# A change to a kernel

A Trainium2 kernel in raw Bass. Each change is traced through the code before it is run; then its result is given, and at the end why.

## The kernel

This version passes the check below. Parts that the changes do not touch are left out, as marked.

~~~python
import concourse.bass as bass
from concourse import mybir
from contextlib import ExitStack
F32 = mybir.dt.float32
F32R = mybir.dt.float32r
I32 = mybir.dt.int32
ALU = mybir.AluOpType
ACT = mybir.ActivationFunctionType
AX = mybir.AxisListType
P = 128
N = 2048
D = 256
TILES = N // P
DC = D // P
# ... lines 15 to 17 left out
HELD = 12
REST = TILES - HELD
XT_PARTS = ((0, 2), (2, 4), (4, 8), (8, 12), (12, 16))
NORM_GROUPS = ((0, 4), (4, 8), (8, 12), (12, 14), (14, 16))
# ... lines 22 to 33 left out
def active(t, lag, count=TILES):
    return not isinstance(t, int) or lag <= t < count + lag
def wait(eng, sem, value):
    if not isinstance(value, int) or value > 0:
        eng.wait_ge(sem, value)
# ... lines 39 to 53 left out
def f32(ap):
    return ap.bitcast(F32)
def build(nc, x, xT, adj, adjT, adj_diag, w0, wqT, bq, wkT, bk, wvT, bv, hwk, hwq, hwv, hwvT, hwo, hwo_rows,
          ident_in, out):
    with ExitStack() as ctx:
        def sb(name, shape, dt=F32):
            return ctx.enter_context(nc.sbuf_tensor(name, shape, dt))
# ... lines 61 to 63 left out
        with nc.sbuf_tensor("XT_low", [P, N], F32) as heads, \
                nc.sbuf_tensor("wv_hi", [P, DC, D + 2], F32R) as wv_hi, \
                nc.sbuf_tensor("wv_lo", [P, DC, D + 2], F32R) as wv_lo:
            pass
        XT = sb("XT", [P, DC, N])
        opA_hi = sb("opA_hi", [P, TILES, D], F32R)
        opA_lo = sb("opA_lo", [P, TILES, D], F32R)
        X2 = sb("X2", [P, TILES, D])
        incidences = sb("incidences", [P, 2, N])
        m_hi = sb("m_hi", [P, DC, D], F32R)
        m_lo = sb("m_lo", [P, DC, D], F32R)
        keyT_hi = sb("keyT_hi", [P, DC, N], F32R)
        keyT_lo = sb("keyT_lo", [P, DC, N], F32R)
        with nc.sbuf_tensor("column_pairs", [P, 2, HELD, 2, P], F32) as column_pairs:
            pass
        raw = sb("raw", [P, 2, N])
# ... lines 80 to 85 stand in the diff
        wvT_sb = sb("wvT_sb", [P, DC, D])
        bq_sb = sb("bq_sb", [P, DC])
        bk_sb = sb("bk_sb", [P, DC])
        bv_sb = sb("bv_sb", [P, D])
        wvo_sb = sb("wvo_sb", [P, DC, D])
        ident = sb("ident", [P, P])
        ones = sb("ones", [P, P])
        deg_count = sb("deg_count", [P, 2, TILES])
        deg, count = deg_count[:, 0, :], deg_count[:, 1, :]
        with nc.sbuf_tensor("sign_out", [P, N], mybir.dt.bfloat16) as sign_out:
            pass
# ... lines 97 to 120 left out
        flag_int = sb("flag_int", [1, 1], I32)
        ysum = sb("ysum", [P, 2, D])
        xn = sb("xn", [P, 2, D])
        stats = sb("stats", [P, 2, 6])
        mv = sb("mv", [P, 2, 2])
        veps = sb("veps", [P, 2, 1])
        rstd = sb("rstd", [P, 2, 1])
        stats0 = sb("stats0", [P, TILES, 6])
        mv0 = sb("mv0", [P, TILES, 2])
        veps0 = sb("veps0", [P, TILES])
        rstd0 = sb("rstd0", [P, TILES])
# ... lines 132 to 137 stand in the diff
        nmax = sb("nmax", [P, 2, 1])
        wsum = sb("wsum", [P, 2, 1])
        rsum = sb("rsum", [P, 1])
        y3 = vf
        diag_rc = qf
        stats3 = sb("stats3", [P, 6])
        mv3 = sb("mv3", [P, 2])
        veps3 = sb("veps3", [P, 1])
        rstd3 = sb("rstd3", [P, 1])
        out_tile = sb("out_tile", [P, 2, D])
        wq_rows, wk_rows = out_tile, xT_tile[:, :, :, :].rearrange("p a c q -> p a (c q)")
        psum = ctx.enter_context(nc.psum_tensor("psum", [P, 8, BLK], F32))
        wide = psum[:, 0:CHUNKS, :]
        bank = [psum[:, CHUNKS + i, :] for i in range(4)]
# ... lines 152 to 160 left out
        branch = [ysum[:, 0, :], ysum[:, 1, :], xn[:, 0, :], xn[:, 1, :]]
# ... lines 162 to 169 left out
        wq_rows_out, wk_rows_out = (wide[:, k, :].rearrange("p (k d) -> p k d", k=DC) for k in (2, 3))
# ... lines 171 to 174 left out
        xT_out2 = bank[3][:, D:2 * D].rearrange("p (c q) -> p c q", c=DC)
        attended = bank[2][:, 0:D]
        mixed = bank[2][:, D:2 * D]
# ... lines 178 to 183 left out
        row_summed, row_counted = sem("row_summed"), sem("row_counted")
        ident_added, col_hi, col_lo, col_used = (sem(n) for n in ("ident_added", "col_hi", "col_lo", "col_used"))
        first_hi, first_lo = sem("first_hi"), sem("first_lo")
        rest_ident, rest_hi, rest_lo = (sem(n) for n in ("rest_ident", "rest_hi", "rest_lo"))
        dve_held, pe_held = sem("dve_held"), sem("pe_held")
        consts = sem("consts")
        xw_done, wvo_ps, wvo_ready = sem("xw_done"), sem("wvo_ps"), sem("wvo_ready")
        norms_done, degree_step, flag_step = sem("norms_done"), sem("degree_step"), sem("flag_step")
        deg1_done, dinv_done, rcount_done = sem("deg1_done"), sem("dinv_done"), sem("rcount_done")
        z_hi, z_lo, totals_done = sem("z_hi"), sem("z_lo"), sem("totals_done")
# ... lines 194 to 204 stand in the diff
                        "added stats mv veps rstd normed stored0 stored1 zeroed")
        head_wq, head_wk, head_wv = (stage[:, 0, k * DC * KD:(k + 1) * DC * KD].rearrange("p (c k) -> p c k", c=DC)
                                     for k in range(3))
        head_wo = stage[0:KD, 1, 0:D]
        head_key_hi, head_key_lo = keyT_hi[0:KD, 0, :], keyT_lo[0:KD, 0, :]
        head_value_hi, head_value_lo = opA_hi[:, :, 0:KD], opA_lo[:, :, 0:KD]
        head_qf, head_q_hi, head_q_lo = qf[0:KD, 0, :], q_hi[0:KD, 0, 0:P], q_lo[0:KD, 0, 0:P]
        head_key_out = wide[0:KD, :, :]
        head_value_out = [bank[2 + k][:, :].rearrange("p (t k) -> p t k", t=TILES // 2) for k in range(2)]
        head_q_out = bank[3][0:KD, 0:P]
# ... lines 215 to 237 left out
        def score_order(u):
            return (0, 2, 1, 3) if isinstance(u, int) and u == 0 else range(CHUNKS)
        def mixed_out(u):
            return mixed_late.get(u, mixed) if isinstance(u, int) else mixed
        def next_pair(t, s):
            return t + 1 if s == 1 and active(t, 1, TILES - 2) else None
# ... lines 244 to 247 left out
        def _(sp):
            def rows(j):
                wait(sp, row_summed, j - 3)
                wait(sp, row_counted, j - 3)
# ... lines 252 to 254 left out
            def column_pair(p):
                wait(sp, col_lo, 2 * (p - 1))
# ... lines 257 to 259 left out
            def transposed_rows(k):
                cols = slice(XT_PARTS[k][0] * P, XT_PARTS[k][1] * P)
                sp.dma_start(XT[:, :, cols], xT[:, :, cols]).then_inc(xT_in[k], 16)
# ... lines 263 to 269 left out
            rows(0)
            first_columns(0)
            sp.wait_ge(row_in[0], 16)
            rows(1)
            first_columns(1)
            transposed_rows(1)
            for p in range(1, TILES // 2):
                rows(2 * p)
                column_pair(p)
                rows(2 * p + 1)
# ... lines 280 to 292 left out
            def blocks1(t, s):
                if isinstance(t, int) and t < 2:
                    sp.wait_ge(col_lo, TILES)
                wait(sp, L1["inc"], (t - 1) * 2)
                wait(sp, L1["signs"], t - 1)
                sp.dma_start(raw[:, s, :], adjT[tile_cols(t), :]).then_inc(L1[f"in{s}"], 16)
            over_tiles(sp, blocks1)
            def attention(t, s):
                if active(t, 4):
# ... lines 302 to 304 left out
                if active(t, 0):
                    if isinstance(t, int) and t < 2:
                        sp.wait_ge(L1["inc"], (TILES - 1 + t) * 2)
                        sp.wait_ge(L1["signs"], TILES - 1 + t)
                    wait(sp, L2["tr_ps"], (t - 1) * CHUNKS)
# ... lines 310 to 332 left out
        def _(pool):
# ... lines 334 to 358 left out
            def norm_scale(L, t, s):
                pool.wait_ge(L["mv"], t + 1)
                nc.gpsimd.tensor_tensor(veps[:, s, :], mv[:, s, 1:2], ln_eps, ALU.add).then_inc(L["veps"], 1)
                pool.wait_ge(L["veps"], t + 1)
                nc.gpsimd.tensor_tensor(rstd[:, s, :], veps[:, s, :], minus_half[:, 0:1], ALU.pow)\
                    .then_inc(L["rstd"], 1)
            def keep_rows(L, t, s):
                pool.wait_ge(L["xn"], t + 1)
                if L is L1:
                    nc.gpsimd.tensor_tensor(X2[:, t, :], xn[:, s, :], bv_sb[:, :], ALU.add).then_inc(L["rows"], 1)
                else:
                    nc.gpsimd.tensor_copy(X[:, t, :], xn[:, s, :]).then_inc(L["rows"], 1)
            def group_scale(g):
                lo, hi = NORM_GROUPS[g]
                part = slice(lo, hi)
                mean, var = (mv0[:, part, k:k + 1].rearrange("p t o -> p (t o)") for k in range(2))
                pool.wait_ge(L0["mv"], hi)
# ... lines 376 to 391 left out
            def step1(t, s):
                if active(t, 0):
# ... lines 394 to 396 left out
            over_tiles(pool, step1)
            def step2(t, s):
                if active(t, 0):
                    norm_scale(L2, t, s)
                    keep_rows(L2, t, s)
                if active(t, 1):
                    u = t - 1
                    pool.wait_ge(L2["mv3"], u + 1)
                    nc.gpsimd.tensor_tensor(veps3[:, :], mv3[:, 1:2], ln_eps, ALU.add)\
                        .then_inc(L2["veps3"], 1)
                    pool.wait_ge(L2["veps3"], u + 1)
# ... lines 408 to 414 stand in the diff
                with pool.Fori(0, TILES) as t:
                    pool.wait_ge(G["mv"], t + 1)
                    nc.gpsimd.tensor_tensor(veps3[:, :], mv3[:, 1:2], ln_eps, ALU.add).then_inc(G["veps"], 1)
                    pool.wait_ge(G["veps"], t + 1)
                    nc.gpsimd.tensor_tensor(rstd3[:, :], veps3[:, :], minus_half[:, 0:1], ALU.pow)\
                        .then_inc(G["rstd"], 1)
        @block.scalar
        def _(act):
            act.dma_start(ident[:, :], ident_in).then_inc(ident_in_sem, 16)
            act.dma_start(w0_sb[:, :, :], w0).then_inc(w0_in, 16)
            act.dma_start(XT[:, :, 0:XT_PARTS[0][1] * P], xT[:, :, 0:XT_PARTS[0][1] * P]).then_inc(xT_in[0], 16)
            act.wait_ge(consts, 5)
            nc.scalar.activation(below_one[:, :], ones[:, 0:1], ACT.Copy, scale=-(1.0 - 2.0 ** -24)).then_inc(consts, 1)
            act.wait_ge(consts, 6)
            def degree(j):
                act.wait_ge(row_in[j % 4], loaded(j, j % 4, 4))
                wait(act, row_summed, j)
                nc.scalar.activation(sign_out[:, :], row_slot[j % 4], ACT.Copy,
                                     accum_out=deg[:, j:j + 1]).then_inc(row_summed, 1)
            def columns_hi(j):
# ... lines 435 to 437 left out
                wait(act, col_used, j - 1)
                nc.scalar.activation(split_block(keyT_hi, j), column_block(j), ACT.Copy).then_inc(col_hi, 1)
            def first_columns_hi(half):
# ... lines 441 to 444 left out
                nc.scalar.activation(split_block(keyT_hi, 0)[:, tiles, :], column_block(0)[:, tiles, :], ACT.Copy)\
                    .then_inc(first_hi if half == 0 else col_hi, 1)
            def operand_hi(j):
                act.wait_ge(dinv_done, j + 1)
                act.wait_ge(xw_done, j + 1)
                nc.scalar.activation(opA_hi[:, j, :], xw_out[j % 2], ACT.Copy, scale=dinv[:, j:j + 1]).then_inc(z_hi, 1)
            def rest_split_hi(r):
# ... lines 452 to 456 left out
                nc.scalar.activation(whole_hi[r], row_slot[r], ACT.Copy).then_inc(rest_hi, 1)
            def head_diagonal(t, s):
                wait(act, L1["rc_ps"], t - 1)
                nc.scalar.activation(diag_rc[:, s, :], ident[:, :], ACT.Copy, scale=rcount[:, bass.ds(t, 1)])\
# ... lines 461 to 471 left out
            def weight_norms():
                act.wait_ge(L1["signs"], TILES - 1)
                act.wait_ge(stage_qk_in, 32)
                for s in range(2):
                    wait(act, norms_done, s)
# ... lines 477 to 479 left out
            def relu(u):
                act.wait_ge(L0["acc"], u // 2 * 2 + 2 if u < HELD else u + 1)
                wait(act, L0["y"], u - 3)
                nc.scalar.activation(branch[u % 4], acc0[u], ACT.Relu, scale=dinv[:, u:u + 1]).then_inc(L0["relu"], 1)
            def norm_group(g):
                act.wait_ge(L0["scale"], 4 * g + 4)
                for u in range(*NORM_GROUPS[g]):
                    nc.scalar.activation(X[:, u, :], X[:, u, :], ACT.Identity, bias=shift0[:, u:u + 1],
                                         scale=rstd0[:, u:u + 1]).then_inc(L0["xn"], 1)
            rest_split_hi(0)
            rest_split_hi(1)
            for u in range(6):
                relu(u)
            rest_split_hi(2)
            relu(6)
            relu(7)
            norm_group(0)
            relu(8)
            rest_split_hi(3)
# ... lines 499 to 505 stand in the diff
                head_diagonal(k, k)
            relu(HELD)
            relu(HELD + 1)
            norm_group(2)
            act.wait_ge(F["m_ps"], 1)
            nc.scalar.activation(fold_columns[:, 0:7], fold_columns_out[:, 0:7], ACT.Copy).then_inc(F["columns"], 1)
            relu(HELD + 2)
            norm_group(3)
            relu(HELD + 3)
            norm_group(4)
            act.wait_ge(w_in, 16 * len(later_weights))
            def fold_hi():
                act.wait_ge(F["columns"], 1)
                nc.scalar.activation(m_hi[:, :, :], m_out, ACT.Copy, scale=ATT_SCALE / 2).then_inc(F["hi"], 1)
                nc.scalar.activation(wv_hi[:, :, 0:D], wvT_sb[:, :, :], ACT.Copy).then_inc(F["hi"], 1)
                nc.scalar.activation(wv_hi[:, :, D:D + 2], fold_columns[:, 0:4].rearrange("p (c k) -> p c k", c=DC),
                                     ACT.Copy).then_inc(F["hi"], 1)
                nc.scalar.activation(q_bias[:, :], fold_columns[:, 4:6], ACT.Copy, scale=ATT_SCALE / 2)\
                    .then_inc(F["columns"], 1)
                nc.scalar.activation(row_bias[:, :], fold_columns[:, 6:7], ACT.Copy).then_inc(F["columns"], 1)
            fold_hi()
            def queries_hi(t, o, q_ps):
                act.wait_ge(L2["q_ps"], t + o + 1)
                wait(act, L2["scores"], t * CHUNKS)
                nc.scalar.activation(q_hi[:, o, :], q_ps, ACT.Identity, bias=q_bias[:, o:o + 1])\
                    .then_inc(L2["q_hi"], 1)
            def step1(t, s):
                for q in range(CHUNKS):
                    if q == 1 and isinstance(t, int) and t == TILES + 1:
                        for o in range(DC):
                            queries_hi(0, o, q_first[o])
                    if q == 1 and active(t, 0):
                        act.wait_ge(L1[f"in{s}"], loaded(t, s))
                        wait(act, L1["signs"], t)
                        nc.scalar.activation(sign_out[:, :], raw[:, s, :], ACT.Sign, bias=below_one[:, :],
                                             accum_out=signs[:, bass.ds(t, 1)]).then_inc(L1["signs"], 1)
                    if q == 1 and active(t, 0, TILES - 2):
                        head_diagonal(t + 2, s)
                    if q == 2 and active(t, 3):
                        w = t - 3
                        act.wait_ge(L1["value_ps"], w + 1)
                        nc.scalar.activation(opA_hi[:, w, :], value_out[:, 0:D], ACT.Copy).then_inc(L1["value_hi"], 1)
                        nc.scalar.activation(row_part[:, bass.ds(w, 1)], value_out[:, D:D + 1], ACT.Identity,
                                             bias=row_bias[:, :]).then_inc(L1["row_part"], 1)
                    if q == 3 and active(t, 2):
                        v = t - 2
                        act.wait_ge(L1["xT_ps"], v + 1)
                        wait(act, L1["value_ps"], v - 1)
                        nc.scalar.activation(keyT_hi[:, :, tile_cols(v)], xT_out1, ACT.Copy).then_inc(L1["key_hi"], 1)
                if isinstance(t, int) and t == 3:
                    act.wait_ge(wvo_ps, DC)
                    for c in range(DC):
                        nc.scalar.activation(wvo_sb[:, c, :], wvo_out[c], ACT.Copy).then_inc(wvo_ready, 1)
                    act.wait_ge(wvo_ready, DC)
                    for k, src in ((0, hwq), (1, hwk)):
# ... lines 561 to 566 stand in the diff
                wait(act, L2["attended"], (u - 1) * CHUNKS + q + 1)
                nc.scalar.activation(part_hi[:, q, :], bank[q % 2][:, :], ACT.Copy).then_inc(L2["w_hi"], 1)
            def step2(t, s):
                pair = next_pair(t, s)
                last = isinstance(t, int) and t == TILES
                if active(t, 1):
                    for q in range(CHUNKS if last else CHUNKS - 1):
                        weights_hi(t - 1, q)
                if active(t, 2):
                    u = t - 2
# ... lines 577 to 582 stand in the diff
                if pair is not None:
                    queries_hi(pair, 0, q_out)
                if active(t, 0):
                    act.wait_ge(L2["nmax"], t + 1)
                    wait(act, L2["rsum"], t - 1)
                    nc.scalar.activation(raw[:, s, :], raw[:, s, :], ACT.Exp, bias=nmax[:, s, :],
                                         accum_out=wsum[:, s, :]).then_inc(L2["exp"], 1)
                if pair is not None:
                    queries_hi(pair, 1, q_out)
            over_tiles(act, step2, lag=2, peel=4, tail=2)
            with act.If(needed(act)):
                def head_operands(h):
                    act.wait_ge(G["key_ps"], h + 1)
                    nc.scalar.activation(head_key_hi, head_key_out, ACT.Copy).then_inc(G["key_hi"], 1)
                    act.wait_ge(G["value_ps"], h + 1)
                    for k in range(2):
                        nc.scalar.activation(head_value_hi[:, k * TILES // 2:(k + 1) * TILES // 2, :],
                                             head_value_out[k], ACT.Copy).then_inc(G["value_hi"], 1)
                def tile(n, t):
                    act.wait_ge(G["qf"], n + 1)
                    nc.scalar.activation(head_q_hi, head_qf, ACT.Copy).then_inc(G["q_hi"], 1)
# ... lines 604 to 606 left out
                    for q in range(CHUNKS):
                        act.wait_ge(G["tr_ps"], n * CHUNKS + q + 1)
                        nc.scalar.activation(part_hi[:, q, :], bank[q % 2][:, :], ACT.Copy).then_inc(G["w_hi"], 1)
                    act.wait_ge(G["head_t_ps"], n + 1)
                    nc.scalar.activation(head_T, head_T_out, ACT.Copy).then_inc(G["head_t"], 1)
                heads_and_tiles(act, head_operands, tile)
        @block.vector
        def _(dve):
            def degree(j):
                dve.wait_ge(row_in[j % 4], loaded(j, j % 4, 4))
                wait(dve, row_counted, j)
                nc.vector.tensor_scalar(part_lo[:, :, :].rearrange("p q n -> p (q n)"), row_slot[j % 4], 0.0, 0.0,
                                        ALU.is_gt, ALU.add, accum_out=count[:, j:j + 1]).then_inc(row_counted, 1)
            def columns_lo(j):
                dve.wait_ge(col_hi, j + 1)
                nc.vector.tensor_tensor(split_block(keyT_lo, j), column_block(j), f32(split_block(keyT_hi, j)),
                                        ALU.subtract).then_inc(col_lo, 1)
            def first_columns_lo(half):
                dve.wait_ge(first_hi if half == 0 else col_hi, 1)
                tiles = slice(half * HELD // 2, (half + 1) * HELD // 2)
                nc.vector.tensor_tensor(split_block(keyT_lo, 0)[:, tiles, :], column_block(0)[:, tiles, :],
                                        f32(split_block(keyT_hi, 0)[:, tiles, :]), ALU.subtract)\
                    .then_inc(first_lo if half == 0 else col_lo, 1)
            def operand_lo(j):
                dve.wait_ge(z_hi, j + 1)
                nc.vector.scalar_tensor_tensor(opA_lo[:, j, :], xw_out[j % 2], dinv[:, j:j + 1], f32(opA_hi[:, j, :]),
                                               ALU.mult, ALU.subtract).then_inc(z_lo, 1)
# ... lines 634 to 637 left out
            def rest_split_lo(r):
# ... lines 639 to 641 left out
                nc.vector.tensor_tensor(whole_lo[r], row_slot[r], f32(whole_hi[r]), ALU.subtract).then_inc(rest_lo, 1)
# ... lines 643 to 655 left out
            def statistics(L, u, b):
                dve.wait_ge(L["y"], u + 1)
                nc.vector.bn_stats(stats[:, b, :], ysum[:, b, :]).then_inc(L["stats"], 1)
                dve.wait_ge(L["stats"], u + 1)
                wait(dve, L["rstd"], u - 1)
                own_instruction(dve, dve_held)
                nc.vector.bn_aggr(mv[:, b, :], stats[:, b, :]).then_inc(L["mv"], 1)
            def norm(L, u, b):
                dve.wait_ge(L["rstd"], u + 1)
                wait(dve, L["rows"], u - 1)
                nc.vector.tensor_scalar(xn[:, b, :], ysum[:, b, :], mv[:, b, 0:1], rstd[:, b, :],
                                        ALU.subtract, ALU.mult).then_inc(L["xn"], 1)
# ... lines 668 to 686 left out
            def sum_and_statistics(u):
# ... lines 688 to 692 left out
                nc.vector.bn_stats(stats0[:, u, :], X[:, u, :]).then_inc(L0["stats"], 1)
                dve.wait_ge(L0["stats"], u + 1)
                nc.vector.bn_aggr(mv0[:, u, :], stats0[:, u, :]).then_inc(L0["mv"], 1)
            rest_add_ident(1)
            rest_split_lo(0)
            rest_split_lo(1)
            for u in range(4):
                sum_and_statistics(u)
            rest_add_ident(2)
            for u in range(4, 6):
                sum_and_statistics(u)
            rest_add_ident(3)
            rest_split_lo(2)
# ... lines 706 to 712 stand in the diff
            incidence_degrees()
            for u in range(HELD, HELD + 2):
                sum_and_statistics(u)
            incidence(0, 0, 0)
            sum_and_statistics(HELD + 2)
            incidence(0, 0, 1)
            sum_and_statistics(HELD + 3)
            dve.wait_ge(w_in, 16 * len(later_weights))
            def full_edges():
                dve.wait_ge(L1["signs"], TILES)
# ... lines 723 to 730 left out
                nc.vector.tensor_tensor(signs[:, :], signs[:, :], diag_sign[:, :], ALU.subtract).then_inc(flag_step, 1)
# ... lines 732 to 742 left out
            def queries_lo(t, o, q_ps):
                dve.wait_ge(L2["q_hi"], t + o + 1)
                nc.vector.scalar_tensor_tensor(q_lo[:, o, :], q_ps, q_bias[:, o:o + 1], f32(q_hi[:, o, :]),
                                               ALU.add, ALU.subtract).then_inc(L2["q_lo"], 1)
            def values_fold_lo():
                dve.wait_ge(F["hi"], 3)
                dve.wait_ge(F["columns"], 3)
                nc.vector.tensor_tensor(wv_lo[:, :, 0:D], wvT_sb[:, :, :], f32(wv_hi[:, :, 0:D]), ALU.subtract)\
                    .then_inc(F["lo"], 1)
                nc.vector.tensor_tensor(wv_lo[:, :, D:D + 2], fold_columns[:, 0:4].rearrange("p (c k) -> p c k", c=DC),
                                        f32(wv_hi[:, :, D:D + 2]), ALU.subtract).then_inc(F["lo"], 1)
            def queries_fold_lo():
                nc.vector.scalar_tensor_tensor(m_lo[:, :, :], m_out, ATT_SCALE / 2, f32(m_hi[:, :, :]),
                                               ALU.mult, ALU.subtract).then_inc(F["lo"], 1)
            def step1(t, s):
                if isinstance(t, int) and t == 2:
                    values_fold_lo()
                if isinstance(t, int) and t == TILES + 1:
                    dve.wait_ge(L2["q_hi"], DC)
# ... lines 762 to 767 stand in the diff
                        mask_scores(0, 0, n, chunk)
                if active(t, 0) and not (isinstance(t, int) and t == 0):
                    incidence(t, s, 0)
                if active(t, 2):
                    wait(dve, L1["xT_ps"], t - 3)
                    norm(L1, t - 2, s)
                if active(t, 0) and not (isinstance(t, int) and t == 0):
                    incidence(t, s, 1)
                if isinstance(t, int) and t == 3:
                    queries_fold_lo()
                if active(t, 2):
                    v = t - 2
                    dve.wait_ge(L1["key_hi"], v + 1)
                    nc.vector.tensor_tensor(keyT_lo[:, :, tile_cols(v)], xT_out1, f32(keyT_hi[:, :, tile_cols(v)]),
                                            ALU.subtract).then_inc(L1["key_lo"], 1)
                if active(t, 3):
# ... lines 784 to 786 left out
                    nc.vector.tensor_tensor(opA_lo[:, w, :], value_out[:, 0:D], f32(opA_hi[:, w, :]), ALU.subtract)\
                        .then_inc(L1["value_lo"], 1)
                if active(t, 1):
# ... lines 790 to 804 left out
                dve.wait_ge(flag_step, 9)
                nc.vector.tensor_tensor(flag_int[0:1, :], flag[0:1, 0:1], flag[0:1, 5:6], ALU.add)\
                    .then_inc(flag_step, 1)
            def weights_lo(u, q):
                dve.wait_ge(L2["w_hi"], u * CHUNKS + q + 1)
                nc.vector.tensor_tensor(part_lo[:, q, :], bank[q % 2][:, :], f32(part_hi[:, q, :]),
                                        ALU.subtract).then_inc(L2["w_lo"], 1)
            def layer2_sum(u, b):
                dve.wait_ge(L2["attended"], (u + 1) * CHUNKS)
                dve.wait_ge(L2["exp"], u + 1)
                nc.vector.reciprocal(rsum[:, :], wsum[:, b, :]).then_inc(L2["rsum"], 1)
# ... lines 816 to 821 stand in the diff
                nc.vector.tensor_tensor(y3[:, :], mixed_out(u), xn[:, b, :], ALU.add).then_inc(L2["y3"], 1)
                dve.wait_ge(L2["y3"], u + 1)
                nc.vector.bn_stats(stats3[:, :], y3[:, :]).then_inc(L2["stats3"], 1)
                dve.wait_ge(L2["stats3"], u + 1)
                own_instruction(dve, dve_held)
                nc.vector.bn_aggr(mv3[:, :], stats3[:, :]).then_inc(L2["mv3"], 1)
            def layer3_norm(u, b):
                dve.wait_ge(L2["rstd3"], u + 1)
                wait(dve, L2[f"stored{b}"], (u - b) * 8)
                nc.vector.tensor_scalar(out_tile[:, b, :], y3[:, :], mv3[:, 0:1], rstd3[:, :],
                                        ALU.subtract, ALU.mult).then_inc(L2["out"], 1)
            def row_shift(u, b):
                dve.wait_ge(L2["masked"], (u + 1) * CHUNKS)
                wait(dve, L2["exp"], u - 1)
# ... lines 836 to 838 left out
                nc.vector.scalar_tensor_tensor(nmax[:, b, :], part, nmax[:, b, :], part,
                                               ALU.subtract, ALU.subtract).then_inc(L2["nmax"], 1)
            def step2(t, s):
                pair = next_pair(t, s)
                if isinstance(t, int) and t == 0:
                    mask_scores(0, 0, CHUNKS - 1, CHUNKS - 1)
                    row_shift(0, 0)
                    return
                if isinstance(t, int) and t == 1:
                    needs_general_path()
                if isinstance(t, int) and t == TILES:
                    weights_lo(t - 1, 0)
                    layer3_sum(t - 3, 1 - s)
                    weights_lo(t - 1, 1)
                    layer2_sum(t - 2, s)
                    statistics(L2, t - 2, s)
# ... lines 855 to 860 stand in the diff
                    layer3_sum(t - 3, 1 - s)
# ... lines 862 to 867 stand in the diff
                    layer2_sum(t - 2, s)
                    statistics(L2, t - 2, s)
                if active(t, 1):
                    weights_lo(t - 1, 0)
                if active(t, 2):
                    norm(L2, t - 2, s)
                if active(t, 3):
                    layer3_sum(t - 3, 1 - s)
                if active(t, 1):
                    weights_lo(t - 1, 1)
                if active(t, 0):
                    dve.wait_ge(L2[f"in{s}"], loaded(t, s))
                    wait(dve, L2["mx"], t)
                    mask_scores(t, s, 0, 0)
                    mask_scores(t, s, 1, 1)
                if active(t, 3):
                    layer3_norm(t - 3, 1 - s)
                if active(t, 1):
# ... lines 886 to 891 stand in the diff
                    mask_scores(t, s, 3, 3)
                    row_shift(t, s)
                if pair is not None:
                    for o in range(DC):
                        queries_lo(pair, o, q_out)
            over_tiles(dve, step2, lag=3, peel=4, tail=2)
            with dve.If(needed(dve)):
                dve.wait_ge(L2["out"], TILES)
                dve.wait_ge(L2["xT_all"], TILES)
                dve.wait_ge(L2["stored0"], 16 * TILES // 2)
                dve.wait_ge(L2["stored1"], 16 * TILES // 2)
# ... lines 903 to 907 left out
                def head_operands(h):
                    dve.wait_ge(G["key_hi"], h + 1)
                    nc.vector.tensor_tensor(head_key_lo, head_key_out.rearrange("p q n -> p (q n)"), f32(head_key_hi),
                                            ALU.subtract).then_inc(G["key_lo"], 1)
                    dve.wait_ge(G["value_hi"], h * 2 + 2)
                    for k in range(2):
                        part = slice(k * TILES // 2, (k + 1) * TILES // 2)
                        nc.vector.tensor_tensor(head_value_lo[:, part, :], head_value_out[k],
                                                f32(head_value_hi[:, part, :]), ALU.subtract)\
                            .then_inc(G["value_lo"], 1)
                def tile(n, t):
# ... lines 919 to 921 left out
                    nc.vector.tensor_tensor(head_q_lo, head_qf, f32(head_q_hi), ALU.subtract).then_inc(G["q_lo"], 1)
# ... lines 923 to 940 left out
                    for q in range(CHUNKS):
                        dve.wait_ge(G["w_hi"], n * CHUNKS + q + 1)
                        nc.vector.tensor_tensor(part_lo[:, q, :], bank[q % 2][:, :], f32(part_hi[:, q, :]),
                                                ALU.subtract).then_inc(G["w_lo"], 1)
                    dve.wait_ge(G["exp"], n + 1)
                    nc.vector.reciprocal(rsum[:, :], wsum[:, 0, :]).then_inc(G["rsum"], 1)
                    dve.wait_ge(G["attended"], n + 1)
                    dve.wait_ge(G["rsum"], n + 1)
                    nc.vector.tensor_scalar(head_padded[:, 0:KD], head_attended, rsum[:, :], None, ALU.mult)\
                        .then_inc(G["head"], 1)
                    dve.wait_ge(G["mixed"], n + 1)
# ... lines 952 to 956 left out
                with dve.Fori(0, TILES // 2) as pair:
                    for s in range(2):
                        t = pair * 2 + s
                        nc.vector.bn_stats(stats3[:, :], X[:, t, :]).then_inc(G["stats"], 1)
                        dve.wait_ge(G["stats"], t + 1)
                        own_instruction(dve, dve_held)
                        nc.vector.bn_aggr(mv3[:, :], stats3[:, :]).then_inc(G["mv"], 1)
                        dve.wait_ge(G["rstd"], t + 1)
                        dve.wait_ge(G[f"stored{s}"], pair * 16 + 16)
                        nc.vector.tensor_scalar(out_tile[:, s, :], X[:, t, :], mv3[:, 0:1], rstd3[:, :],
                                                ALU.subtract, ALU.mult).then_inc(G["normed"], 1)
        @block.tensor
        def _(pe):
            def transformed(v):
                wait(pe, z_lo, v - 1)
# ... lines 972 to 1006 left out
            def rest_sum(r):
# ... lines 1008 to 1011 left out
                for j in range(TILES):
                    hi, lo = (whole[r][:, j * P:(j + 1) * P] for whole in (whole_hi, whole_lo))
                    nc.tensor.matmul(acc, hi, opA_hi[:, j, :], start=j == 0, stop=False)
                    nc.tensor.matmul(acc, hi, opA_lo[:, j, :], start=False, stop=False)
                    last = nc.tensor.matmul(acc, lo, opA_hi[:, j, :], start=False, stop=j == TILES - 1)
                last.then_inc(L0["acc"], 1)
            def head_columns(t, s):
                pe.wait_ge(L1["rc_diag"], t + 1)
                wait(pe, L1["heads"], (t - 1) * 2)
# ... lines 1021 to 1026 left out
                    j = q * SUB + k
                    last = nc.tensor.matmul(acc_weighted[s], inc[s][:, j * P:(j + 1) * P], X[:, j, :],
                                            start=j == 0, stop=j == TILES - 1)
                if q == CHUNKS - 1:
                    last.then_inc(L1["acc"], 1)
            def fold_rows():
                pe.wait_ge(w_in, 16 * len(later_weights))
                for rows_out, wT in ((wq_rows_out, wqT_sb), (wk_rows_out, wkT_sb)):
                    for k in range(DC):
                        for c in range(DC):
                            last = nc.tensor.transpose(rows_out[:, k, c * P:(c + 1) * P], wT[:, c, k * P:(k + 1) * P],
# ... lines 1038 to 1045 stand in the diff
                        nc.tensor.matmul(m_out[:, c, :], wq_rows[:, k, cols], wk_rows[:, k, :],
                                         start=k == 0, stop=k == DC - 1)
                    for k in range(DC):
                        nc.tensor.matmul(fold_columns_out[:, 2 * c:2 * c + 2], wq_rows[:, k, cols],
                                         bk_sb[:, k:k + 1].broadcast_to([P, 2]), start=k == 0, stop=k == DC - 1)
                    for k in range(DC):
                        nc.tensor.matmul(fold_columns_out[:, 4 + c:5 + c], wk_rows[:, k, cols], bq_sb[:, k:k + 1],
                                         start=k == 0, stop=k == DC - 1)
                for k in range(DC):
                    last = nc.tensor.matmul(fold_columns_out[:, 6:7], bq_sb[:, k:k + 1].broadcast_to([P, P]),
                                            bk_sb[:, k:k + 1], start=k == 0, stop=k == DC - 1)
                last.then_inc(F["m_ps"], 1)
# ... lines 1058 to 1067 left out
            def queries(t, o, q_ps):
                wait(pe, L2["q_lo"], t + o)
# ... lines 1070 to 1084 left out
            def values(v):
                pe.wait_ge(L1["key_lo"], v + 1)
                wait(pe, L1["value_lo"], v)
                if isinstance(v, int) and v == 0:
                    pe.wait_ge(F["lo"], 2)
                for c in range(DC):
                    hi, lo = (key[:, c, tile_cols(v)] for key in (keyT_hi, keyT_lo))
                    nc.tensor.matmul(value_out, hi, wv_hi[:, c, :], start=c == 0, stop=False)
                    nc.tensor.matmul(value_out, hi, wv_lo[:, c, :], start=False, stop=False)
                    last = nc.tensor.matmul(value_out, lo, wv_hi[:, c, :],
                                            start=False, stop=c == DC - 1)
                last.then_inc(L1["value_ps"], 1)
            def step1(t, s):
                if isinstance(t, int) and t == TILES + 1:
# ... lines 1099 to 1103 left out
                for q in range(CHUNKS):
                    if q == 1 and isinstance(t, int) and t == TILES:
                        pe.wait_ge(L1["key_lo"], 2)
                        pe.wait_ge(F["lo"], 3)
# ... lines 1108 to 1117 left out
                    if q == 1 and isinstance(t, int) and t == TILES + 1:
                        pe.wait_ge(L1["y"], TILES)
                        scores(0, 0, 1)
                    if active(t, 0):
                        if q == 0:
                            if isinstance(t, int) and t < 2:
                                pe.wait_ge(L0["relu"], TILES - 1 + t)
                            wait(pe, L1["y"], t - 1)
                        if isinstance(t, int) and t == 0:
                            pe.wait_ge(L0["xn"], (q + 1) * SUB)
                        incidence_sum(t, s, q)
                        if q == CHUNKS - 1 and active(t, 0, TILES - 2):
                            head_columns(t + 2, s)
                    if q == 0 and active(t, 2):
                        values(t - 2)
                    if q == 0 and isinstance(t, int) and t == 2:
# ... lines 1134 to 1140 left out
                    if q == 2 and active(t, 1):
                        v = t - 1
                        if isinstance(t, int) and t == 1:
                            pe.wait_ge(F["columns"], 1)
                        pe.wait_ge(L1["xn"], v + 1)
                        wait(pe, L1["key_lo"], v)
                        for c in range(DC):
                            last = nc.tensor.transpose(xT_out1[:, c, :], xn[:, 1 - s, c * P:(c + 1) * P], ident[:, :])
                        last.then_inc(L1["xT_ps"], 1)
# ... lines 1150 to 1153 left out
            def transpose_weights(v, b, q):
                if q == 0:
                    pe.wait_ge(L2["exp"], v + 1)
                wait(pe, L2["w_lo"], v * CHUNKS + q - 1)
# ... lines 1158 to 1162 left out
            def attend(v, q):
                if q == 0:
                    wait(pe, L2["y"], v)
                    wait(pe, L2["y3"], v - 1)
                pe.wait_ge(L2["w_lo"], v * CHUNKS + q + 1)
                for k in range(SUB):
                    j = q * SUB + k
                    hi, lo = (part[:, q, k * P:(k + 1) * P] for part in (part_hi, part_lo))
                    nc.tensor.matmul(attended, hi, opA_hi[:, j, :], start=j == 0, stop=False)
                    nc.tensor.matmul(attended, hi, opA_lo[:, j, :], start=False, stop=False)
                    last = nc.tensor.matmul(attended, lo, opA_hi[:, j, :], start=False, stop=j == TILES - 1)
# ... lines 1174 to 1194 stand in the diff
                scores(t, s, q)
            def last_attends():
                v, b = TILES - 1, (TILES - 1) % 2
                transpose_weights(v, b, 2)
                attend(v, 0)
                transpose_weights(v, b, 3)
                attend(v, 1)
                transpose_rows(v - 1, 1 - b, TILES)
                attend(v, 2)
                mix(v - 1, 1 - b)
                attend(v, 3)
            def step2(t, s):
                if isinstance(t, int) and t == 0:
                    return
                if isinstance(t, int) and t == TILES:
                    last_attends()
                    return
                next_ready = isinstance(t, int) and t == TILES - 1
                pair = next_pair(t, s)
                scored, weighed = active(t, 0), active(t, 1)
                first = isinstance(t, int) and t == 1
# ... lines 1216 to 1229 left out
                    score_chunk(t, s, 1)
                if weighed:
                    transpose_weights(t - 1, 1 - s, 2)
                if scored:
                    score_chunk(t, s, 2)
                if active(t, 2):
                    all_read = t + 2 - s if scored else TILES
                    transpose_rows(t - 2, s, min(all_read, TILES) if isinstance(t, int) else all_read)
                if weighed:
                    transpose_weights(t - 1, 1 - s, 3)
# ... lines 1240 to 1246 stand in the diff
                if weighed:
                    if first:
                        pe.wait_ge(flag_step, 7)
                    attend(t - 1, 0)
                    attend(t - 1, 1)
                if pair is not None:
                    queries(pair, 1, q_out)
                if weighed:
                    if next_ready:
                        transpose_weights(t, s, 0)
# ... lines 1257 to 1261 left out
            with pe.If(needed(pe)):
# ... lines 1263 to 1278 left out
                def tile(n, t):
# ... lines 1280 to 1300 left out
                    for q in range(CHUNKS):
                        pe.wait_ge(G["w_lo"], n * CHUNKS + q + 1)
                        for k in range(SUB):
                            j = q * SUB + k
                            hi, lo = (part[:, q, k * P:(k + 1) * P] for part in (part_hi, part_lo))
                            nc.tensor.matmul(head_attended, hi, head_value_hi[:, j, :], start=j == 0, stop=False)
                            nc.tensor.matmul(head_attended, hi, head_value_lo[:, j, :], start=False, stop=False)
                            last = nc.tensor.matmul(head_attended, lo, head_value_hi[:, j, :], start=False,
# ... lines 1309 to 1313 left out
                    nc.tensor.matmul(head_mixed, head_T[0:KD, :], head_wo, start=True, stop=True)\
                        .then_inc(G["mixed"], 1)
                heads_and_tiles(pe, head_operands, tile)
def kernel(x, adj, L0_gnn_weight, L2_gnn_Wq, L2_gnn_bq, L2_gnn_Wk, L2_gnn_bk, L2_gnn_Wv, L2_gnn_bv,
# ... lines 1318 to 1327 left out
    arrays = dict(
        x=x.reshape(TILES, P, D).transpose(1, 0, 2),
        xT=chunked(x.T),
# ... lines 1331 to 1353 left out
~~~

## The check

Each version is built for the chip and then run in the instruction-level simulator with its race detector on. The run must end, and the outputs must be finite and agree with the reference within bounds. A version can fail by a data race, a semaphore race, a deadlock, NaN or inf, wrong values, a read of memory that it has not written, or a refusal by the build. The simulator fills memory that was never written with NaN and refuses most reads of bytes that still belong to an earlier tile.

## Change 1, to the kernel above

~~~diff
--- before.py
+++ after.py
@@ -80,6 +80,8 @@
         stage = sb("stage", [P, 2, HK * D // P])
         part_hi = sb("part_hi", [P, CHUNKS, BLK], F32R)
         part_lo = sb("part_lo", [P, CHUNKS, BLK], F32R)
+        with nc.sbuf_tensor("wvo_lo", [P, DC, D], F32R) as wvo_lo:
+            pass
         w0_sb = sb("w0_sb", [P, DC, D])
         wqT_sb = sb("wqT_sb", [P, DC, D])
         wkT_sb = sb("wkT_sb", [P, DC, D])
@@ -132,6 +134,9 @@
         mean_rstd0 = sb("mean_rstd0", [P, TILES])
         shift0 = sb("shift0", [P, TILES])
         xT_tile = sb("xT_tile", [P, 2, DC, P])
+        x3T_hi = sb("x3T_hi", [P, 2, DC, P], F32R)
+        x3T_lo = sb("x3T_lo", [P, 2, DC, P], F32R)
+        wvo_hi = sb("wvo_hi", [P, DC, D], F32R)
         vf = sb("vf", [P, D])
         qf = sb("qf", [P, DC, P])
         mx = sb("mx", [P, CHUNKS])
@@ -194,11 +199,11 @@
         def named(prefix, names):
             return {n: sem(f"{prefix}_{n}") for n in names.split()}
         L0 = named("l0", "acc relu y stats mv scale xn")
-        F = named("fold", "rows_ps wq_rows wk_rows m_ps hi lo columns")
+        F = named("fold", "rows_ps rows m_ps hi lo columns")
         L1 = named("l1", "in0 in1 rc_diag rc_ps heads inc acc y stats mv veps rstd xn rows "
                          "signs xT_ps key_hi key_lo value_ps row_part value_hi value_lo")
         L2 = named("l2", "in0 in1 q_ps q_hi q_lo scores masked mx nmax exp tr_ps w_hi w_lo attended "
-                         "rsum y stats mv veps rstd xn rows xT_ps xT xT_all mixed "
+                         "rsum y stats mv veps rstd xn rows xT_ps xT xT_lo xT_all mixed "
                          "y3 stats3 mv3 veps3 rstd3 out stored0 stored1")
         G = named("l3", "weights key_ps key_hi key_lo value_ps value_hi value_lo adj_in q_ps qf q_hi q_lo "
                         "scores penalty taken masked mx exp tr_ps w_hi w_lo attended rsum head head_t_ps head_t mixed "
@@ -408,7 +413,7 @@
                     nc.gpsimd.tensor_tensor(rstd3[:, :], veps3[:, :], minus_half[:, 0:1], ALU.pow)\
                         .then_inc(L2["rstd3"], 1)
                 if active(t, 0):
-                    pool.wait_ge(L2["xT"], t + 1)
+                    pool.wait_ge(L2["xT"], t * 2 + 2)
                     nc.gpsimd.tensor_copy(XT[:, :, tile_cols(t)], xT_tile[:, s, :, :]).then_inc(L2["xT_all"], 1)
             over_tiles(pool, step2, lag=1)
             with pool.If(needed(pool)):
@@ -499,7 +504,7 @@
             for u in range(9, HELD):
                 relu(u)
             act.wait_ge(F["rows_ps"], 1)
-            nc.scalar.activation(wq_rows[:, :, :], wq_rows_out, ACT.Copy).then_inc(F["wq_rows"], 1)
+            nc.scalar.activation(wq_rows[:, :, :], wq_rows_out, ACT.Copy).then_inc(F["rows"], 1)
             norm_group(1)
             act.wait_ge(rcount_done, 1)
             for k in range(2):
@@ -561,6 +566,9 @@
                         act.dma_start(stage[:, k, :], src).then_inc(stage_qk_in, 16)
                 if isinstance(t, int) and t == TILES - 2:
                     weight_norms()
+                if isinstance(t, int) and t == TILES - 2:
+                    act.wait_ge(wvo_ready, DC)
+                    nc.scalar.activation(wvo_hi[:, :, :], wvo_sb[:, :, :], ACT.Copy).then_inc(wvo_ready, 1)
             over_tiles(act, step1, lag=3, peel=4, tail=2)
             def weights_hi(u, q):
                 act.wait_ge(L2["tr_ps"], u * CHUNKS + q + 1)
@@ -577,6 +585,7 @@
                     act.wait_ge(L2["xT_ps"], u + 1)
                     wait(act, L2["mixed"], u - 1)
                     wait(act, L2["xT_all"], u - 1)
+                    nc.scalar.activation(x3T_hi[:, s, :, :], xT_out2, ACT.Copy).then_inc(L2["xT"], 1)
                     nc.scalar.activation(xT_tile[:, s, :, :], xT_out2, ACT.Copy).then_inc(L2["xT"], 1)
                 if active(t, 1) and not last:
                     weights_hi(t - 1, CHUNKS - 1)
@@ -706,7 +715,7 @@
             for u in range(6, 9):
                 sum_and_statistics(u)
             dve.wait_ge(F["rows_ps"], 2)
-            nc.vector.tensor_copy(wk_rows, wk_rows_out).then_inc(F["wk_rows"], 1)
+            nc.vector.tensor_copy(wk_rows, wk_rows_out).then_inc(F["rows"], 1)
             rest_split_lo(3)
             for u in range(9, HELD):
                 sum_and_statistics(u)
@@ -762,6 +771,9 @@
                     for o in range(DC):
                         queries_lo(0, o, q_first[o])
                     full_edges()
+                    dve.wait_ge(wvo_ready, DC + 1)
+                    nc.vector.tensor_tensor(wvo_lo[:, :, :], wvo_sb[:, :, :], f32(wvo_hi[:, :, :]), ALU.subtract)\
+                        .then_inc(wvo_ready, 1)
                 if isinstance(t, int) and t == TILES + 2:
                     dve.wait_ge(L2["in0"], 16)
                     for n, chunk in enumerate(score_order(0)[:3]):
@@ -816,6 +828,11 @@
                 dve.wait_ge(L2["rsum"], u + 1)
                 nc.vector.scalar_tensor_tensor(ysum[:, b, :], attended, rsum[:, :], X2[:, u, :],
                                                ALU.mult, ALU.add).then_inc(L2["y"], 1)
+            def transposed_rows_lo(u, b):
+                dve.wait_ge(L2["xT"], u * 2 + 2)
+                wait(dve, L2["mixed"], u - 1)
+                nc.vector.tensor_tensor(x3T_lo[:, b, :, :], xT_out2, f32(x3T_hi[:, b, :, :]), ALU.subtract)\
+                    .then_inc(L2["xT_lo"], 1)
             def layer3_sum(u, b):
                 dve.wait_ge(L2["mixed"], u + 1)
                 wait(dve, L2["out"], u)
@@ -855,6 +872,7 @@
                     weights_lo(t - 1, 2)
                     norm(L2, t - 2, s)
                     weights_lo(t - 1, 3)
+                    transposed_rows_lo(t - 2, s)
                     layer3_norm(t - 3, 1 - s)
                     return
                 if isinstance(t, int) and t == TILES + 1:
@@ -862,6 +880,7 @@
                     layer2_sum(t - 2, s)
                     statistics(L2, t - 2, s)
                     norm(L2, t - 2, s)
+                    transposed_rows_lo(t - 2, s)
                     layer3_norm(t - 3, 1 - s)
                     return
                 if active(t, 2):
@@ -886,6 +905,8 @@
                     weights_lo(t - 1, 2)
                 if active(t, 0):
                     mask_scores(t, s, 2, 2)
+                if active(t, 2):
+                    transposed_rows_lo(t - 2, s)
                 if active(t, 1):
                     weights_lo(t - 1, 3)
                 if active(t, 0):
@@ -1038,8 +1059,7 @@
                                                        ident[:, :])
                     last.then_inc(F["rows_ps"], 1)
             def fold_products():
-                pe.wait_ge(F["wq_rows"], 1)
-                pe.wait_ge(F["wk_rows"], 1)
+                pe.wait_ge(F["rows"], 2)
                 for c in range(DC):
                     cols = slice(c * P, (c + 1) * P)
                     for k in range(DC):
@@ -1174,21 +1194,26 @@
                 last.then_inc(L2["attended"], 1)
             def transpose_rows(u, b, queries_read):
                 pe.wait_ge(L2["xn"], u + 1)
-                wait(pe, L2["xT"], u)
+                wait(pe, L2["xT"], u * 2)
+                wait(pe, L2["xT_lo"], u)
                 pe.wait_ge(L2["q_lo"], queries_read)
                 for c in range(DC):
                     last = nc.tensor.transpose(xT_out2[:, c, :], xn[:, b, c * P:(c + 1) * P], ident[:, :])
                 last.then_inc(L2["xT_ps"], 1)
             def mix(u, b):
-                pe.wait_ge(L2["xT"], u + 1)
+                pe.wait_ge(L2["xT_lo"], u + 1)
+                if isinstance(u, int) and u == 0:
+                    pe.wait_ge(wvo_ready, DC + 2)
                 if isinstance(u, int) and u in mixed_late:
                     pe.wait_ge(L2["masked"], (TILES - 1) * CHUNKS + u - (TILES - 3) + 1)
                 else:
                     wait(pe, L2["y3"], u)
                     pe.wait_ge(L2["y"], u + 1)
                 for c in range(DC):
-                    last = nc.tensor.matmul(mixed_out(u), xT_tile[:, b, c, :], wvo_sb[:, c, :],
-                                            start=c == 0, stop=c == DC - 1)
+                    nc.tensor.matmul(mixed_out(u), x3T_hi[:, b, c, :], wvo_hi[:, c, :], start=c == 0, stop=False)
+                    nc.tensor.matmul(mixed_out(u), x3T_hi[:, b, c, :], wvo_lo[:, c, :], start=False, stop=False)
+                    last = nc.tensor.matmul(mixed_out(u), x3T_lo[:, b, c, :], wvo_hi[:, c, :],
+                                            start=False, stop=c == DC - 1)
                 last.then_inc(L2["mixed"], 1)
             def score_chunk(t, s, q):
                 pe.wait_ge(L2["masked"], (t - 1) * CHUNKS + q + 1)
@@ -1240,7 +1265,8 @@
                 if scored:
                     score_chunk(t, s, 3)
                 if pair is not None:
-                    wait(pe, L2["xT"], t - 1)
+                    wait(pe, L2["xT"], (t - 1) * 2)
+                    wait(pe, L2["xT_lo"], t - 1)
                     queries(pair, 0, q_out)
                 if active(t, 2):
                     mix(t - 2, s)
~~~

### Trace

1. The hunks in order.
 - SBUF: `wvo_lo` opened and closed just before `w0_sb`; `x3T_hi`, `x3T_lo`, `wvo_hi` added after `xT_tile`.
 - Semaphores: `F["wq_rows"]` and `F["wk_rows"]` become `F["rows"]`; `L2["xT_lo"]` is new.
 - Pool: the wait on `L2["xT"]` becomes `t * 2 + 2`.
 - ACT: `F["rows"]` increment; `wvo_hi` copy at t = TILES-2; `x3T_hi` copy before `xT_tile`, both on `xT`.
 - DVE: `F["rows"]` increment; `wvo_lo` subtract at t = TILES+1; `transposed_rows_lo` at three call sites.
 - PE: `fold_products` waits for 2; `transpose_rows`, `mix` and the wait before `queries(pair, 0, ...)` use new counts; `mix` does three matmuls per chunk.

2. `wvo_lo` is [P, 2, 256] at 4 bytes, 2048 B, released at once, so the next allocation, `w0_sb` (also 2048 B), takes the same bytes. Is `w0_sb` still live at the write? The write is in DVE `step1` at t = 17. `w0_sb` feeds the xw products; `operand_hi` waits `xw_done` and DVE waits `z_hi` per tile, so DVE follows every xw product long before. `w0` has its own semaphore and one printed load. The printed lines show no later reader of `w0_sb`. The overlay closes.

3. SBUF growth is 3 × 2048 B = 6 KiB. `stage` and lines 97 to 120 hide sizes, so no total can be formed. The new tensors follow `sign_out` and the other overlays, so no printed overlay moves.

4. `F["rows"]`: ACT adds 1 after `wq_rows`, DVE adds 1 after `wk_rows`. Can `pe.wait_ge(F["rows"], 2)` be met by the wrong increment? There are exactly two, one per engine, so 2 means both whichever comes first. The wait is on the total; nothing printed waits for 1. Closed.

5. `wvo_ready`: ACT's two copies at t = 3 bring it to DC = 2. At t = 14 ACT waits 2, writes `wvo_hi`, making 3. DVE at t = 17 waits DC + 1 = 3, so `wvo_sb` and `wvo_hi` are landed; it writes `wvo_lo`, making 4. PE at mix u = 0 waits DC + 2 = 4. Is u = 0 a Python int there? It is `mix(t - 2, s)` at t = 2; the neighbouring code tests step2 t = 1 as an int and dve/act peel 4; PE's over_tiles call is left out. The increments are chained by waits, so no wait has a choice. The t = 14 condition is the one `weight_norms` already uses.

6. `L2["xT"]` now counts two per tile, both from ACT. Tile u: `x3T_hi` gives 2u+1, `xT_tile` gives 2u+2. Pool waits 2t+2: 2, 4, ..., 32, and so sees `xT_tile`. DVE waits 2u+2. PE `transpose_rows(u)` waits 2u and `xT_lo` u: both readers of the previous tile are past. Before `queries` at t odd: t = 1 gives 0 and 0; t = 13 gives 24 and 12, that is tiles 0 to 11, the last being t-2 = 11. Correct.

7. `bank[3]` of PSUM is shared by `xT_out2` and, going by the waits, by the query outputs. Can DVE's new read meet another engine there? The Trainium skill's PSUM page says even two reads by different engines on one bank and quadrant collide. Against ACT: DVE waits for 2u+2, after both ACT copies. Against PE transposes: `xT_lo` u guards. Against PE queries: `xT_lo` t-1 guards o = 0, and o = 1 is later in the PE's order. ACT `queries_hi` follows `q_ps`, so it follows DVE too. In the other direction `transpose_rows` already waits for `q_lo` up to `queries_read`, so old query reads are finished. Closed.

8. Double buffers. ACT writing `x3T_hi[:, s]` for u waits `mixed` u-1, so mix(u-2), the last use of that slot, is done; DVE's read of it came before mix(u-2) through `xT_lo`. DVE writing `x3T_lo` waits the same count. In layer 2 `xT_tile` now has only Pool as reader, and `xT_all` u-1 remains. `mix` dropping its `xT` wait loses nothing: `xT_lo` u+1 follows `xT` 2u+2.

9. Is there a cycle in a middle trip, t = 8? ACT: weights_hi(7, 0..2), the copies for u = 6, weights_hi(7, 3). PE: score 2, transpose_rows(6), transpose_weights(7, 3), score 3, mix(6). DVE: norm(6), weights_lo 0 and 1, masks, weights_lo(7, 2), mask 2, transposed_rows_lo(6), weights_lo(7, 3). The new DVE wait needs ACT's copies, which need transpose_rows(6), `mixed` 5 and `xT_all` 5. The transpose needs norm(6), already issued on DVE, and `xT_lo` 6 from t = 7. transpose_weights(7, 3) needs `w_lo` 30, reached after weights_lo(7, 1). Pool can lag without blocking, since tile 4's copy suffices. No cycle.

10. Last trips. At t = 16 ACT runs all four weights_hi(15, .), then copies u = 14. DVE runs weights_lo 2, norm(14), weights_lo 3, then transposed_rows_lo(14). PE: attend 1, transpose_rows(14), attend 2, mix(14), attend 3. mix(14) needs `xT_lo` 15; DVE reaches that needing only tr_ps 64 (issued before attend 1) and the transpose. attend 3 is behind mix but DVE does not need it before. At t = 17 DVE runs layer3_sum(14) on `mixed` 15, then layer2_sum(15), norm(15), transposed_rows_lo(15); PE follows with transpose_rows(15) waiting `xT` 30 and `xT_lo` 15, then mix(15). It drains.

11. Accumulation: `mix` is `start` at c = 0 on its first matmul only and `stop` on the last of six. The skill says `first_mm` clears bits over the whole bank, and `attended` shares `bank[2]`. In steady trips mix(t-2) precedes attend(t-1, 0). In `last_attends` mix(14) falls inside an open attend group; `mixed_late` and its `masked` wait point to another output, whose definition is left out, and the pre-change mix also began with `start` there. The six matmuls are consecutive, so nothing clears between them.

12. Operands: both subtracts on DVE read at most one PSUM tensor and start at partition 0; the matmuls pair F32R with F32R, output 256 columns. hi·hi + hi·lo + lo·hi leaves only the tiny lo·lo term.

13. No fault follows from the printed lines. The riskiest new access is DVE's read of `xT_out2` in `bank[3]`, closed against ACT's copies by DVE's wait for 2u+2, and against PE by `wait(pe, L2["xT_lo"], t - 1)` before the queries and `wait(pe, L2["xT_lo"], u)` before the transposes. Unseen SBUF space and unseen users of `w0_sb` are what remains. The forecast is a pass.

Verdict before the run: it passes the check (chance of passing: 87 in 100).

### Result

The version passed the check.

## Why change 1 passed

A near version failed with a data race:

~~~text
PsumBankConflict: PSUM bank conflict (core 0): DVE READ(psum) and the earlier Activation READ(psum) both use PSUM bank 7, partitions 0-31, and nothing orders them: the earlier instruction is Activation instruction #198 and engine DVE is only synchronized with Activation instructions through #197.
Prior Instruction I-1099 : ACT Activation out=[dt.float32@xT_tile_set:[[512, 128], [1, 256]]] in=[dt.float32@psum_set+3840:[[4096, 128], [1, 256]], 0, 1, 0] func=ActivationFunctionType.Copy  update:S[l2_xT]++1
[cut]
~~~

From that version to this one:

~~~diff
--- before.py
+++ after.py
@@ -830,5 +830,5 @@
                                                ALU.mult, ALU.add).then_inc(L2["y"], 1)
             def transposed_rows_lo(u, b):
-                dve.wait_ge(L2["xT"], 2 * u + 1)
+                dve.wait_ge(L2["xT"], u * 2 + 2)
                 wait(dve, L2["mixed"], u - 1)
                 nc.vector.tensor_tensor(x3T_lo[:, b, :, :], xT_out2, f32(x3T_hi[:, b, :, :]), ALU.subtract)\
@@ -873,4 +873,5 @@
                     norm(L2, t - 2, s)
                     weights_lo(t - 1, 3)
+                    transposed_rows_lo(t - 2, s)
                     layer3_norm(t - 3, 1 - s)
                     return
@@ -880,4 +881,5 @@
                     statistics(L2, t - 2, s)
                     norm(L2, t - 2, s)
+                    transposed_rows_lo(t - 2, s)
                     layer3_norm(t - 3, 1 - s)
                     return
~~~

The place most easily broken is PSUM bank 7, the index of `bank[3]` in the message, where `xT_out2` lies. Two engines now read it for each tile: ACT twice, into `x3T_hi` and then `xT_tile`, each adding 1 to `L2["xT"]`, and DVE once in `transposed_rows_lo`.

The line that keeps it right is `dve.wait_ge(L2["xT"], u * 2 + 2)`. Tile u's counts are 2u+1 after the first copy and 2u+2 after the second, so DVE starts only when both ACT reads are finished.

The near version had `dve.wait_ge(L2["xT"], 2 * u + 1)`. That covers the data DVE needs, `x3T_hi`, but leaves the `xT_tile` copy free to run beside DVE's read. The message names that pair: a DVE read of bank 7 and the earlier Activation #198, a copy to `xT_tile` that updates `l2_xT`, with DVE synchronized only through #197. The deciding rule is on the PSUM page and in the message: two engines may not use one bank and quadrant unordered, two reads included.

Toward PE, `wait(pe, L2["xT_lo"], u)` in `transpose_rows` and `wait(pe, L2["xT_lo"], t - 1)` before `queries` keep later bank 7 writes behind DVE's read. The two further calls serve tiles 14 and 15, which `mix` waits for through `xT_lo`.

On a chip. No chip run of this version is shown, and a pass in the simulator leaves that open.

The trace in hindsight. The forecast was right. Step 7 decided it: "DVE waits for 2u+2, after both ACT copies", with the rule that reads collide too; step 6 supplied the counts.

One detail of step 9 is false: it lists `norm(6)` on DVE before both `weights_lo` calls, while in a middle trip the code runs `weights_lo(t - 1, 0)` first, then `norm(t - 2, s)`, and `weights_lo(t - 1, 1)` later. Its finding of no cycle does not change, because `norm(6)` still comes before `transposed_rows_lo(6)` on DVE. 

Step 2 rested on left-out readers of `w0_sb`, step 3 on unseen sizes, step 5 on the left-out PE `over_tiles` call, and step 11 on the left-out definition of `mixed_late`. The pass settles these for the checker: the build fitted, and no race or wrong value appeared. Step 10's drain at t = 16 and 17 is borne out by the run ending.

To carry over. When an added engine reads a PSUM bank that another engine reads several times per tile, check that its wait counts the last of those reads, not only the one that makes its input, unless the later reads are ordered behind its own, since unordered reads of one bank and quadrant conflict.
